# A change to a kernel

A Trainium2 kernel in Tile for eight cores. Each change is traced through the code before it is run; then its result is given, and at the end why.

## The inputs

From the reference program:

~~~python
kernel_name = 'mk_sandwich_d1_jaxref_r8_28b76e'
_drawn_inputs = setup_float32
def setup_float32(seed: int=0):
    np.random.seed(seed)
    _w = jnp.asarray
    def _L0_attn_setup():
        import jax, jax.numpy as jnp
        import numpy as np
        N_HEAD = 32
        ROPE_BASE = 10000.0
        def _rope_cos_sin(T, n_elem, dtype):
            theta = 1.0 / ROPE_BASE ** (jnp.arange(0, n_elem, 2, dtype=dtype) / n_elem)
            seq_idx = jnp.arange(T, dtype=dtype)
            idx_theta = jnp.outer(seq_idx, theta)
            idx_theta2 = jnp.concatenate([idx_theta, idx_theta], axis=-1)
            return (jnp.cos(idx_theta2), jnp.sin(idx_theta2))
        def _apply_rope(x, cos, sin):
            d2 = x.shape[-1] // 2
            rot = jnp.concatenate([-x[..., d2:], x[..., :d2]], axis=-1)
            return x * cos + rot * sin
        key = jax.random.key(0)
        k1, k2, k3, k4 = jax.random.split(key, 4)
        B, T, C = (1, 256, 512)
        s_in = 1.0 / np.sqrt(C)
        return {'x': jax.random.normal(k1, (B, T, C), jnp.float32), 'w_attn': jax.random.normal(k2, (3 * C, C), jnp.float32) * s_in, 'w_proj': jax.random.normal(k3, (C, C), jnp.float32) * s_in, 'adapter_wte': jax.random.normal(k4, (10, C), jnp.float32), 'gating': jnp.ones((1,), jnp.float32)}
    _L0_attn_in = _L0_attn_setup()
    def _L0_ffn_setup():
        import jax, jax.numpy as jnp
        import numpy as np
        D = 512
        F = 1376
        B, S = (4, 256)
        key = jax.random.key(0)
        k_x, k_g, k_u, k_d = jax.random.split(key, 4)
        scale = 0.02
        return {'x': jax.random.normal(k_x, (B, S, D), dtype=jnp.float32), 'W_gate': jax.random.normal(k_g, (F, D), dtype=jnp.float32) * scale, 'W_up': jax.random.normal(k_u, (F, D), dtype=jnp.float32) * scale, 'W_down': jax.random.normal(k_d, (D, F), dtype=jnp.float32) * scale}
    _L0_ffn_in = _L0_ffn_setup()
    _d = {'L0_attn_x': _L0_attn_in['x'], 'L0_attn_w_attn': _L0_attn_in['w_attn'], 'L0_attn_w_proj': _L0_attn_in['w_proj'], 'L0_attn_adapter_wte': _L0_attn_in['adapter_wte'], 'L0_attn_gating': _L0_attn_in['gating'], 'L0_ffn_W_gate': _L0_ffn_in['W_gate'], 'L0_ffn_W_up': _L0_ffn_in['W_up'], 'L0_ffn_W_down': _L0_ffn_in['W_down']}
    _x0 = _d['L0_attn_x']
    _d['L0_attn_x'] = jax.random.normal(jax.random.fold_in(jax.random.key(0), 1), (2, 1024, 512), dtype=_x0.dtype)
    del _x0
    return _d
def setup_float32(seed=0):
    import zlib
    import numpy as np
    out = dict(_drawn_inputs(seed))
    spreads = {}
    factors = {}
    for name, (base, spread) in spreads.items():
        noise = np.random.default_rng([zlib.crc32(name.encode()), seed]).standard_normal(out[name].shape)
        drawn = base * np.exp(spread * noise) if base else spread * noise
        out[name] = jnp.asarray(drawn.astype(out[name].dtype))
    for name, factor in factors.items():
        out[name] = (out[name] * factor).astype(out[name].dtype)
    return out
def setup_inputs():
    return {k: jnp.asarray(v).astype(jnp.bfloat16) for k, v in setup_float32(0).items()}
~~~

## The kernel

This version passes the check below.

~~~python
from contextlib import ExitStack
import numpy as np
import ml_dtypes
import concourse.bass as bass
from concourse import mybir
BF = mybir.dt.bfloat16
F32 = mybir.dt.float32
ACTF = mybir.ActivationFunctionType
ALU = mybir.AluOpType
AX = mybir.AxisListType
T = 1024
C = 512
HD = 16
NH = 8
AT = 10
FH = 688
EXCH = [(0, 512), (512, 512)]
GQ = 256
SAFE = 1e26
def input_shard_spec():
    return {
        "L0_attn_w_proj": (("core_a", "core_b", "hbm"), None),
        "L0_ffn_W_gate": ("core_a", ("core_b", "hbm")),
        "L0_ffn_W_up": ("core_a", ("core_b", "hbm")),
        "L0_ffn_W_down": (("core_a", "core_b", "hbm"), None),
    }
def _constants():
    bf = ml_dtypes.bfloat16
    theta = 1.0 / 10000.0 ** (np.arange(0, HD, 2, dtype=np.float32) / HD)
    ang = np.outer(np.arange(T, dtype=np.float32), theta)
    ang = np.concatenate([ang, ang], axis=1).T
    cos = np.tile(np.cos(ang), (NH, 1)).astype(bf)
    sin = np.tile(np.sin(ang), (NH, 1)).astype(bf)
    rot = np.zeros((128, 128), np.float32)
    for h in range(NH):
        for d in range(8):
            rot[h * HD + d + 8, h * HD + d] = -1.0
            rot[h * HD + d, h * HD + d + 8] = 1.0
    p = np.arange(128)
    pos = p // HD
    head = 4 * (pos // 2 % 2) + 2 * (pos // 4) + pos % 2
    small = np.zeros((128, 32), np.float32)
    for m in range(4):
        small[:, 24 + m] = pos % 4 == m
    for h in range(NH):
        small[:, 8 + h] = head == h
        small[:80, 16 + h] = p[:80] // AT == h
    small[:, 2] = 1e-5
    small[:, 3] = -0.5
    sq = np.concatenate([np.eye(128), rot], axis=1).astype(bf)
    return np.concatenate([cos, sin], axis=1), sq, small
def kernel(tc, ins, outs):
    nc = tc.nc
    pid = nc.partition_id()
    batch = pid // 4
    hg = pid % 4
    trig_np, sq_np, small_np = _constants()
    trig_d = nc.inline_tensor(trig_np, name="trig")
    sq_d = nc.inline_tensor(sq_np, name="sqc")
    small_d = nc.inline_tensor(small_np, name="smallc")
    x = ins["L0_attn_x"]
    w_attn = ins["L0_attn_w_attn"]
    w_proj = ins["L0_attn_w_proj"]
    wte = ins["L0_attn_adapter_wte"]
    gating = ins["L0_attn_gating"]
    Wg = ins["L0_ffn_W_gate"]
    Wu = ins["L0_ffn_W_up"]
    Wd = ins["L0_ffn_W_down"]
    out = outs[0]
    groups = [list(range(8))]
    V, G, A, PE = nc.vector, nc.gpsimd, nc.scalar, nc.tensor
    ET = mybir.EngineType
    st = ExitStack()
    with st:
        cst = st.enter_context(tc.sbuf_pool(name="cst", bufs=1))
        wk = st.enter_context(tc.sbuf_pool(name="wk", bufs=2))
        pS = st.enter_context(tc.psum_pool(name="pS", bufs=2))
        pY = st.enter_context(tc.psum_pool(name="pY", bufs=1))
        pM = st.enter_context(tc.psum_pool(name="pM", bufs=3))
        st.enter_context(tc.manual_schedule(engines={ET.PE, ET.Activation, ET.DVE, ET.SP, ET.Pool}))
        def ctile(shape, dt, name):
            return cst.tile(shape, dt, name=name)
        xres = [ctile([128, C], BF, f"xres{e}") for e in range(2)]
        def load_x(e, eng):
            eng.dma_start(out=xres[e][:], in_=x[:, bass.ds(pid * 64 + 512 * e, 64), :])
        def load_w(i, eng):
            rows = w_attn[bass.ds(hg * 128 + i * C, 128), :]
            eng.dma_start(out=wat[:, i, :], in_=rows)
        sq = ctile([128, 256], BF, "sq")
        small = ctile([128, 32], F32, "small")
        wat = ctile([128, 3, C], BF, "wat")
        trig = ctile([128, 2, T], BF, "trig")
        trig_src = trig_d[:, :].rearrange("p (a t) -> p a t", a=2)
        wte8 = ctile([80, C], BF, "wte8")
        gt = ctile([80, 1], BF, "gt")
        wpn = ctile([64, C], BF, "wpn")
        wdn = ctile([64, 2 * FH], BF, "wdn")
        wdl = ctile([64, 96], BF, "wdl")
        wgu = ctile([128, 2, 6, 128], BF, "wgu")
        load_x(0, nc.sync)
        nc.scalar.dma_start(out=sq[:], in_=sq_d[:, :])
        load_w(0, nc.scalar)
        load_x(1, nc.sync)
        load_w(1, nc.scalar)
        load_w(2, nc.sync)
        nc.gpsimd.dma_start(out=small[:], in_=small_d[:, :])
        nc.scalar.dma_start(out=trig[:, :, 0:512], in_=trig_src[:, :, 0:512])
        nc.sync.dma_start(out=wpn[:], in_=w_proj[:, :])
        nc.sync.dma_start(out=wdn[:], in_=Wd[:, :])
        nc.sync.dma_start(out=wdl[:].rearrange("p (a f) -> p a f", a=2),
                          in_=Wd[:, :].rearrange("p (a f) -> p a f", a=2)[:, :, 640:688])
        for i, w in enumerate((Wg, Wu)):
            nc.sync.dma_start(out=wgu[:, i, 0:5, :], in_=w[0:640, :].rearrange("(t p) c -> p t c", p=128))
            nc.sync.dma_start(out=wgu[0:48, i, 5, :], in_=w[640:688, :])
        nc.sync.dma_start(out=trig[:, :, 512:T], in_=trig_src[:, :, 512:T])
        nc.gpsimd.dma_start(out=wte8[:], in_=wte[None, :, :].broadcast_to([NH, AT, C]))
        nc.gpsimd.dma_start(out=gt[:], in_=gating[None, :].broadcast_to([80, 1]))
        xTr = [ctile([128, 8, 4, 64], BF, f"xTr{e}") for e in range(2)]
        wpdall = ctile([128, 8, 15, 64], BF, "wpdall")
        wgall = ctile([128, 8, 2, FH], BF, "wgall")
        rcs = [ctile([128, 8, nq // 8], BF, f"rc{e}") for e, (q0, nq) in enumerate(EXCH)]
        oalls = [[ctile([128, 8, C], BF, "oall0")], [None, ctile([128, 8, 256], BF, "oall11")]]
        oalls[1][0] = ctile([128, 8, 257], BF, "oall10")
        rcx = [ctile([128, 8, 64], BF, f"rcx{e}") for e in range(2)]
        oallx = [[ctile([128, 8, C], BF, f"oallx{e}")] for e in range(2)]
        shared = [t[:] for t in xTr + [wpdall, wgall] + rcs + oalls[0] + oalls[1] + rcx + oallx[0] + oallx[1]]
        cx = st.enter_context(tc.collective(replica_groups=groups, shared_outs=shared, sems=len(shared)))
        sems = dict(zip([ap.tensor.name for ap in shared], cx.sems))
        incs = {}
        def send(dst, dst_ap, src, **pattern):
            k = dst[:].tensor.name
            incs[k] = cx.remote_dma_broadcast_einops(dst_ap, src, remote_sem=sems[k], **pattern)
        def arrive(dst):
            k = dst[:].tensor.name
            cx.wait_inc(sems[k], incs[k], acquire=[dst[:]])
        A2A = dict(rearrange="R p (S t) -> S p R t")
        AG = dict(repeat="R p f -> S p R f")
        ident = sq[:, 0:128]
        rotT = sq[:, 128:256]
        mhalf = small[:, 3:4]
        wm = ctile([128, 256], BF, "wm")
        V.memset(wm[:], 0.0)
        avb = ctile([80, NH, HD + 1], BF, "avb")
        G.memset(avb[:], 0.0)
        zero = wm[:, 0:128]
        va = ctile([128, 8, NH, 32], BF, "va")
        G.memset(va[:], 1.0)
        wpd = ctile([128, 15, 64], BF, "wpd")
        V.memset(wpd[96:128, 14, :], 0.0)
        junk = ctile([128, 8], BF, "junk")
        A.activation(junk[:], wm[:, 0:8], ACTF.Exp)
        ps = pM.tile([128, 256], F32, name="ps_warm", tag="m")
        for i in range(20):
            PE.matmul(ps[:], wm[:, 0:128], wm[:], start=True, stop=True)
        ycur = {0: pY.tile([128, 2, 256], F32, name="y")}
        started = set()
        def warm(k):
            if ycur:
                ((g, y),) = ycur.items()
            else:
                g, y = None, pY.tile([128, 2, 256], F32, name="y")
            for i in range(k):
                PE.matmul(y[:, 0, :], zero, wm[:], start=g not in started, stop=True, skip_group_check=True)
        def rstd_of(rs, var, n, p=128):
            V.tensor_scalar(rs, var, 1e-5, None, ALU.add)
            G.tensor_tensor(rs, rs, mhalf[0:p, :].broadcast_to([p, n]), ALU.pow)
        waT = ctile([128, 3, 4, 128], BF, "waT")
        def attn_weight(i):
            ps = pM.tile([128, 4, 128], BF, name="ps_wa", tag="m")
            for cc in range(4):
                o = ps[:, cc, :]
                if i < 2:
                    o = o.rearrange("p (r h e) -> p h r e", r=2, h=2)
                PE.transpose(o, wat[:, i, cc * 128:(cc + 1) * 128], ident)
            A.copy(waT[:, i, :, :], ps[:])
        xTs = [ctile([128, 2, 4, 4, 64], BF, f"xTs{e}") for e in range(2)]
        qk = ctile([128, 2, T], BF, "qk")
        kT = ctile([128, 4, T], BF, "kT")
        def stat_rows(src, n):
            s6 = wk.tile([128, 6], F32, name="s6", bufs=4)
            mv = wk.tile([128, 2], F32, name="mvt", bufs=4)
            rs = wk.tile([128, 1], F32, name="rst", bufs=4)
            V.bn_stats(s6[0:n, :], src)
            V.bn_aggr(mv[0:n, :], s6[0:n, :])
            rstd_of(rs[0:n, :], mv[0:n, 1:2], 1, n)
            return mv, rs
        def tokens(e, mv, rs):
            xn = wk.tile([128, C], BF, name="xn")
            V.tensor_scalar(xn[:], xres[e][:], mv[:, 0:1], rs[:], ALU.subtract, ALU.mult)
            for b in range(2):
                ps = pM.tile([128, 4, 64], BF, name="ps_xt", tag="m")
                for cc in range(4):
                    PE.transpose(ps[:, cc, :], xn[64 * b:64 * b + 64, cc * 128:(cc + 1) * 128],
                                 ident[64 * b:64 * b + 64, 64 * b:64 * b + 64])
                (A.copy if b else V.tensor_copy)(
                    xTs[e][:, b, :, :, :], ps[:, None, :, :].broadcast_to([128, 4, 4, 64]))
            send(xTr[e], xTr[e][:].rearrange("p r a t -> p r (a t)"), xTs[e][:].rearrange("p b s a t -> p (b s a t)"),
                 **A2A)
        def quarter(qt, act=False):
            copy = A.copy if act else V.tensor_copy
            xr, r0 = xTr[qt // 2], 4 * (qt % 2)
            sl = slice(qt * 256, qt * 256 + 256)
            ps = pM.tile([128, 2, 256], F32, name="ps_qk", tag="m")
            for i in range(2):
                for cc in range(4):
                    PE.matmul(ps[:, i, :], waT[:, i, cc, :], xr[:, r0:r0 + 4, cc, :], start=cc == 0, stop=cc == 3)
                if i == 0 and not act:
                    yield
            yield
            raw = wk.tile([128, 2, 256], BF, name="raw")
            copy(raw[:], ps[:])
            t1 = wk.tile([128, 2, 256], BF, name="t1")
            t2 = wk.tile([128, 2, 256], BF, name="t2")
            V.tensor_tensor(t1[:], raw[:], trig[:, 0:1, sl].broadcast_to([128, 2, 256]), ALU.mult)
            yield
            ps = pM.tile([128, 2, 256], F32, name="ps_rot", tag="m")
            PE.matmul(ps[:].rearrange("p i t -> p (i t)"), rotT, raw[:].rearrange("p i t -> p (i t)"), start=True,
                      stop=True)
            yield
            V.tensor_tensor(t2[:], ps[:], trig[:, 1:2, sl].broadcast_to([128, 2, 256]), ALU.mult)
            V.tensor_tensor(qk[:, :, sl], t1[:], t2[:], ALU.add)
            for m in range(4):
                V.tensor_scalar(kT[:, m, sl], qk[:, 1, sl], small[:, 24 + m:25 + m], None, ALU.mult)
            yield
            ps = pM.tile([128, 2, NH, HD], F32, name="ps_v", tag="m")
            for t in range(2):
                for cc in range(4):
                    for b in range(2):
                        PE.matmul(ps[64 * b:64 * b + 64, t, :, :], xr[:, r0 + 2 * t + b, cc, :], waT[:, 2, cc, :],
                                  start=cc == 0, stop=cc == 3)
            yield
            copy(va[:, qt * 2:qt * 2 + 2, :, 0:HD], ps[:])
            yield
        akb = ctile([128, NH, AT], BF, "akb")
        def adapter():
            wteT = ctile([128, 4, 80], BF, "wteT")
            ps = pM.tile([128, 4, 80], BF, name="ps_wte", tag="m")
            for cc in range(4):
                PE.transpose(ps[:, cc, :], wte8[:, cc * 128:(cc + 1) * 128], ident[0:80, 0:80])
            A.copy(wteT[:], ps[:])
            yield
            hmg = ctile([80, NH], F32, "hmg")
            V.tensor_scalar(hmg[:], small[0:80, 16:24], gt[:], None, ALU.mult)
            V.tensor_copy(avb[:, :, HD], small[0:80, 16:24])
            ps = pM.tile([128, 512], F32, name="ps_ak", tag="m")
            for cc in range(4):
                PE.matmul(ps[:, 0:AT], waT[:, 1, cc, :], wteT[:, cc, 0:AT], start=cc == 0, stop=cc == 3)
            V.tensor_tensor(akb[:], ps[:, None, 0:AT].broadcast_to([128, NH, AT]),
                            small[:, 8:16].unsqueeze(2).broadcast_to([128, NH, AT]), ALU.mult)
            ps = pM.tile([128, 512], F32, name="ps_av", tag="m")
            for cc in range(4):
                PE.matmul(ps[0:80, 0:128], wteT[:, cc, :], waT[:, 2, cc, :], start=cc == 0, stop=cc == 3)
            V.tensor_tensor(avb[:, :, 0:HD], ps[0:80, 0:128].rearrange("p (h d) -> p h d", h=NH),
                            hmg[:].unsqueeze(2).broadcast_to([80, NH, HD]), ALU.mult)
            yield
        wgT = ctile([128, 2, FH], BF, "wgT")
        wgl = ctile([128, 4, 2, 2, 48], BF, "wgl")
        def chunk_in(c):
            if c < 10:
                f0 = (c // 5) * FH + (c % 5) * 128
                return wdn[:, f0:f0 + 128]
            return wdl[:]
        def wpd_part():
            ps = pM.tile([128, 16, 64], BF, name="ps_wpd", tag="m")
            for cc in range(4):
                PE.transpose(ps[:, cc, :], wpn[:, cc * 128:(cc + 1) * 128], ident[0:64, 0:64])
            for c in range(11):
                np_ = 128 if c < 10 else 96
                PE.transpose(ps[0:np_, 4 + c, :], chunk_in(c), ident[0:64, 0:64])
            V.tensor_copy(wpd[:, 0:14, :], ps[:, 0:14, :])
            V.tensor_copy(wpd[0:96, 14, :], ps[0:96, 14, :])
            send(wpdall, wpdall[:].rearrange("p r a b -> p r (a b)"), wpd[:].rearrange("p a b -> p (a b)"), **AG)
        def wgu_part():
            for i in range(2):
                ps = pM.tile([128, FH], BF, name="ps_wg", tag="m")
                for c in range(6):
                    k = 128 if c < 5 else 48
                    PE.transpose(ps[:, c * 128:c * 128 + k], wgu[0:k, i, c, :], ident[0:k, 0:k])
                yield
                V.tensor_copy(wgT[:, i, :], ps[:])
            send(wgall, wgall[:].rearrange("p r a b -> p r (a b)"), wgT[:].rearrange("p a b -> p (a b)"), **AG)
            yield
        def ffn_arrive():
            arrive(wpdall)
            arrive(wgall)
            G.tensor_copy(wgl[:].rearrange("p g u b f -> p (g u) b f"),
                          wgall[:, :, :, 640:688].rearrange("p (b g) u f -> p (g u) b f", b=2))
        yTs = [ctile([128, nq], BF, f"yT{e}") for e, (q0, nq) in enumerate(EXCH)]
        def width(g, j):
            return GQ if j <= 2 * g else 128
        def scores(g, j, hf):
            n = width(g, j)
            qs = g * GQ + GQ - n
            s = pS.tile([128, 2, 2, 256], F32, name="s")
            for eo in range(2):
                for r in range(2):
                    rr = 64 * r
                    PE.matmul(s[:, r, eo, 0:n], kT[rr:rr + 64, 2 * hf + eo, j * 128:(j + 1) * 128],
                              qk[rr:rr + 64, 0, qs:qs + n], start=eo == 0, stop=True, skip_group_check=True)
            return s
        def expo(g, j, hf, s):
            n = width(g, j)
            pt = wk.tile([128, 4, 256], BF, name="pt", bufs=6)
            A.activation(pt[:, :, 0:n], s[:, :, :, 0:n].rearrange("p a b n -> p (a b) n"), ACTF.Exp, scale=0.25)
            if j >= 2 * g:
                d = pt[:, :, 0:128]
                G.affine_select(d, d, pattern=[[0, 4], [1, 128]], compare_op=ALU.is_ge, fill=0.0, base=0,
                                channel_multiplier=-1)
            return pt
        sums = ctile([128, 4, 2, 2, NH], F32, "sums")
        sums_ok = ctile([128, 128], BF, "sums_ok")
        ones = ctile([128, 1], BF, "ones")
        G.memset(ones[:], 1.0)
        ot1 = ctile([128, 513], BF, "ot1")
        G.memset(ot1[:, 256:257], 1.0)
        def adapter_part(g):
            sa = pM.tile([128, 512], F32, name="sa", tag="m")
            PE.matmul(sa[0:80, 0:GQ], akb[:], qk[:, 0, g * GQ:g * GQ + GQ], start=True, stop=True)
            pa = wk.tile([80, GQ], BF, name="pa")
            A.activation(pa[:], sa[0:80, 0:GQ], ACTF.Exp, scale=float(1.0 / np.sqrt(C)))
            yield
            ya = pM.tile([128, 2, NH, HD + 1], F32, name="ya", tag="m")
            for u in range(2):
                PE.matmul(ya[:, u, :, :].rearrange("p h d -> p (h d)"), pa[:, u * 128:u * 128 + 128],
                          avb[:].rearrange("p h d -> p (h d)"), start=u == 0, stop=True, skip_group_check=True)
            yield
            rda = sums[:, g, 0, :, :]
            V.reciprocal(rda, ya[:, :, :, HD])
            V.tensor_tensor(yad[g][:].rearrange("p u h d -> p (u h) d"),
                            ya[:, :, :, 0:HD].rearrange("p u h d -> p (u h) d"),
                            rda.rearrange("p u h -> p (u h)").unsqueeze(2).broadcast_to([128, 2 * NH, HD]),
                            ALU.mult)
            yield
        def av(g, j, hf, pt):
            n = width(g, j)
            if g not in ycur:
                ycur[g] = pY.tile([128, 2, GQ], F32, name="y")
            y = ycur[g]
            started.add(g)
            for r in range(4):
                PE.matmul(y[32 * r:32 * r + 32, hf, GQ - n:GQ], va[:, j, 4 * hf + r, :], pt[:, r, 0:n],
                          start=j == 0 and hf == 0, stop=True, skip_group_check=True)
        yraw, yad = {}, {}
        yX = [ctile([128, nq], BF, f"yX{e}") for e, (q0, nq) in enumerate(EXCH)]
        def check_sums():
            flat = sums[:].rearrange("p g a u h -> p (g a u h)")
            lim = wk.tile([128, 128], F32, name="lim")
            V.tensor_scalar(lim[:], flat, 1.0 / SAFE, SAFE, ALU.max, ALU.min)
            V.tensor_tensor(sums_ok[:], lim[:], flat, ALU.is_equal)
        def count_sums():
            ps = pM.tile([128, 512], F32, name="ps_ok", tag="m")
            PE.matmul(ps[0:1, 0:128], ones[:], sums_ok[:], start=True, stop=True)
            least = wk.tile([1, 1], F32, name="least")
            V.tensor_reduce(least[:], ps[0:1, 0:128], AX.X, ALU.min)
            V.tensor_scalar(ot1[0:1, 256:257], least[:], 128.0, None, ALU.is_ge)
        def guard():
            ok = ctile([1, 1], mybir.dt.int32, "ok")
            V.tensor_reduce(ok[:], oalls[1][0][0:1, :, 256], AX.X, ALU.min)
            sure = nc.values_load(ok[:], engines=[ET.PE, ET.Activation, ET.DVE, ET.Pool, ET.SP], min_val=0, max_val=1)
            with tc.If(sure < 1):
                for e in range(2):
                    exact(e)
                    send(rcx[e], rcx[e][:], yX[e][:], **A2A)
                for e in range(2):
                    for _ in layer_tail(e, True):
                        pass
        def exact(e):
            for u in range(EXCH[e][1] // 128):
                qt = EXCH[e][0] // 128 + u
                q = slice(qt * 128, qt * 128 + 128)
                K = qt * 128 + 128
                yx = wk.tile([128, NH, HD + 1], F32, name="yx", bufs=1)
                for h in range(NH):
                    r, m = h // 2 % 2, 2 * (h // 4) + h % 2
                    rows = slice(64 * r, 64 * r + 64)
                    sp = pS.tile([128, T], F32, name="sp", tag="s")
                    sx = wk.tile([128, T], F32, name="sx", bufs=1)
                    for k0 in range(0, K, 512):
                        k1 = min(K, k0 + 512)
                        PE.matmul(sp[:, k0:k1], qk[rows, 0, q], kT[rows, m, k0:k1], start=True, stop=True)
                    V.tensor_copy(sx[:, 0:K], sp[:, 0:K])
                    d = sx[:, K - 128:K]
                    G.affine_select(d, d, pattern=[[-1, 128]], compare_op=ALU.is_ge, fill=-3e38, base=0,
                                    channel_multiplier=1)
                    mx = wk.tile([128, 1], F32, name="mx")
                    V.tensor_reduce(mx[:], sx[:, 0:K], AX.X, ALU.max)
                    V.tensor_scalar(mx[:], mx[:], -0.25, None, ALU.mult)
                    px = wk.tile([128, T], BF, name="px", bufs=1)
                    A.activation(px[:, 0:K], sx[:, 0:K], ACTF.Exp, bias=mx[:], scale=0.25)
                    pp = pS.tile([128, 8, 128], BF, name="pp", tag="s")
                    for j in range(qt + 1):
                        PE.transpose(pp[:, j, :], px[:, j * 128:j * 128 + 128], ident)
                    pt = wk.tile([128, 8, 128], BF, name="ptx", bufs=1)
                    V.tensor_copy(pt[:, 0:qt + 1, :], pp[:, 0:qt + 1, :])
                    yo = pS.tile([128, 32], F32, name="yo", tag="s")
                    for j in range(qt + 1):
                        PE.matmul(yo[:], pt[:, j, :], va[:, j, h, :], start=j == 0, stop=j == qt)
                    V.tensor_copy(yx[:, h, :], yo[:, 0:HD + 1])
                rx = wk.tile([128, NH], F32, name="rx")
                V.reciprocal(rx[:], yx[:, :, HD])
                V.tensor_tensor(yx[:, :, 0:HD], yx[:, :, 0:HD], rx[:].unsqueeze(2).broadcast_to([128, NH, HD]), ALU.mult)
                sa = pS.tile([128, NH, AT], F32, name="sax", tag="s")
                PE.matmul(sa[:].rearrange("p h a -> p (h a)"), qk[:, 0, q], akb[:].rearrange("p h a -> p (h a)"),
                          start=True, stop=True)
                ma = wk.tile([128, NH], F32, name="ma")
                V.tensor_reduce(ma[:], sa[:], AX.X, ALU.max)
                da = wk.tile([128, NH, AT], F32, name="da", bufs=1)
                V.tensor_tensor(da[:], sa[:], ma[:].unsqueeze(2).broadcast_to([128, NH, AT]), ALU.subtract)
                pa = wk.tile([128, NH * AT], BF, name="pax")
                A.activation(pa[:], da[:].rearrange("p h a -> p (h a)"), ACTF.Exp, scale=float(1.0 / np.sqrt(C)))
                pq = pS.tile([128, 128], BF, name="pq", tag="s")
                PE.transpose(pq[0:80, :], pa[:], ident)
                pat = wk.tile([80, 128], BF, name="pat")
                V.tensor_copy(pat[:], pq[0:80, :])
                ya = pS.tile([128, NH, HD + 1], F32, name="yax", tag="s")
                PE.matmul(ya[:].rearrange("p h d -> p (h d)"), pat[:], avb[:].rearrange("p h d -> p (h d)"),
                          start=True, stop=True)
                V.reciprocal(rx[:], ya[:, :, HD])
                za = wk.tile([128, NH, HD], F32, name="za", bufs=1)
                V.tensor_tensor(za[:], ya[:, :, 0:HD], rx[:].unsqueeze(2).broadcast_to([128, NH, HD]), ALU.mult)
                yb = wk.tile([128, NH, HD], BF, name="yb")
                V.tensor_tensor(yb[:], yx[:, :, 0:HD], za[:], ALU.add)
                pz = pS.tile([128, 128], BF, name="pz", tag="s")
                PE.transpose(pz[:], yb[:].rearrange("p h d -> p (h d)"), ident)
                V.tensor_copy(yX[e][:, u * 128:u * 128 + 128], pz[:])
        def finish_y(g):
            q0 = g * GQ
            if g < 3:
                yield 1
            raw = yraw.pop(g)
            yp = pM.tile([128, 2, NH, 32], BF, name="yp", tag="m")
            for u in range(2):
                for hf in range(2):
                    PE.transpose(yp[:, u, 4 * hf:4 * hf + 4, :].rearrange("p r d -> p (r d)"),
                                 raw[:, hf, u * 128:u * 128 + 128], ident)
            rd = sums[:, g, 1, :, :]
            yy = wk.tile([128, 2, NH, HD], BF, name="yy")
            V.reciprocal(rd, yp[:, :, :, HD])
            V.tensor_tensor(yy[:].rearrange("p u h d -> p (u h) d"),
                            yp[:, :, :, 0:HD].rearrange("p u h d -> p (u h) d"),
                            rd.rearrange("p u h -> p (u h)").unsqueeze(2).broadcast_to([128, 2 * NH, HD]),
                            ALU.mult)
            V.tensor_tensor(yy[:], yy[:], yad.pop(g)[:], ALU.add)
            if g == 3:
                warm(10)
            yield 1
            ps = pM.tile([128, 2, 128], BF, name="ps_yt", tag="m")
            for u in range(2):
                PE.transpose(ps[:, u, :], yy[:, u, :, :].rearrange("p h d -> p (h d)"), ident)
            for e, (e0, nq) in enumerate(EXCH):
                if e0 <= q0 < e0 + nq:
                    V.tensor_copy(yTs[e][:, q0 - e0:q0 - e0 + GQ], ps[:].rearrange("p u n -> p (u n)"))
                    if q0 + GQ == e0 + nq:
                        send(rcs[e], rcs[e][:], yTs[e][:], **A2A)
                        if g == 3:
                            warm(8)
                        tails.append(layer_tail(e))
            yield
        prog = {}
        def layer_tail(e, again=False):
            q0, nq = EXCH[e]
            t = nq // 8
            n = 2 * t
            fin = again or e == 1
            if not fin:
                yield 2
                ffn_arrive()
            rc = (rcx if again else rcs)[e]
            oall = (oallx if again else oalls)[e]
            arrive(rc)
            ps = pM.tile([128, 512], F32, name="ps_pr", tag="m")
            for cc in range(4):
                for b in range(2):
                    PE.matmul(ps[b * t:(b + 1) * t, :], rc[:, 4 * b + cc, :], wpdall[:, :, cc, :],
                              start=cc == 0, stop=cc == 3)
            mv, rs = stat_rows(ps[0:n, :], n)
            yield 1
            x1 = wk.tile([128, C], F32, name="x1")
            V.scalar_tensor_tensor(x1[:], ps[:], rs[:], xres[e][:], ALU.mult, ALU.add)
            shift = wk.tile([128, 1], F32, name="shift")
            V.tensor_tensor(shift[:], mv[:, 0:1], rs[:], ALU.mult)
            mv, rs = stat_rows(x1[0:n, :], n)
            yield 1
            if fin and not again:
                warm(20)
            x1s = wk.tile([128, C], F32, name="x1s")
            G.tensor_tensor(x1s[:], x1[:], shift[:].broadcast_to([128, C]), ALU.subtract)
            xm = wk.tile([128, C], BF, name="xm")
            V.tensor_scalar(xm[0:n, :], x1[0:n, :], mv[0:n, 0:1], rs[0:n, :], ALU.subtract, ALU.mult)
            yield 1
            if not fin:
                yield 1
            ps = pM.tile([128, 4, 128], BF, name="ps_xt2", tag="m")
            for cc in range(4):
                PE.transpose(ps[:, cc, 0:n], xm[0:n, cc * 128:(cc + 1) * 128], ident[0:n, 0:n])
            x2T = wk.tile([128, 4, 128], BF, name="x2T")
            V.tensor_copy(x2T[:, :, 0:n], ps[:, :, 0:n])
            if fin and not again:
                warm(5)
                check_sums()
            yield 1
            hT = wk.tile([128, 11, 128], BF, name="hT")
            def gate_up(c0, ps, gus=(0, 1)):
                ncn = min(2, 11 - c0)
                np_ = 128 if c0 < 10 else 96
                for gu in gus:
                    for ci in range(ncn):
                        c = c0 + ci
                        for cc in range(4):
                            if c < 10:
                                f0 = (c % 5) * 128
                                lhs = wgall[:, cc + 4 * (c // 5), gu, f0:f0 + 128]
                            else:
                                lhs = wgl[:, cc, gu, :, :].rearrange("p b f -> p (b f)")
                            PE.matmul(ps[0:np_, gu, ci, 0:n], lhs, x2T[:, cc, 0:n], start=cc == 0, stop=cc == 3)
            def silu(c0, ps):
                ncn = min(2, 11 - c0)
                np_ = 128 if c0 < 10 else 96
                sg = wk.tile([128, 2, 128], F32, name="sg")
                A.activation(sg[0:np_, 0:ncn, 0:n], ps[0:np_, 0, 0:ncn, 0:n], ACTF.Silu)
                V.tensor_tensor(hT[0:np_, c0:c0 + ncn, 0:n], sg[0:np_, 0:ncn, 0:n], ps[0:np_, 1, 0:ncn, 0:n], ALU.mult)
            def silu_act(c0, ps):
                ncn = min(2, 11 - c0)
                np_ = 128 if c0 < 10 else 96
                th = wk.tile([128, 2, 128], BF, name="th")
                A.activation(th[0:np_, 0:ncn, 0:n], ps[0:np_, 0, 0:ncn, 0:n], ACTF.Tanh, scale=0.5)
                return th
            def silu_dve(c0, ps, th):
                ncn = min(2, 11 - c0)
                np_ = 128 if c0 < 10 else 96
                sg = wk.tile([128, 2, 128], F32, name="sg")
                V.scalar_tensor_tensor(sg[0:np_, 0:ncn, 0:n], th[0:np_, 0:ncn, 0:n], 1.0, ps[0:np_, 0, 0:ncn, 0:n],
                                       ALU.add, ALU.mult)
                V.scalar_tensor_tensor(hT[0:np_, c0:c0 + ncn, 0:n], sg[0:np_, 0:ncn, 0:n], 0.5,
                                       ps[0:np_, 1, 0:ncn, 0:n], ALU.mult, ALU.mult)
            def down(c0, ps):
                for c in range(c0, min(11, c0 + 2)):
                    np_ = 128 if c < 10 else 96
                    PE.matmul(ps[0:n, :], hT[0:np_, c, 0:n], wpdall[0:np_, :, 4 + c, :], start=c == 0, stop=c == 10)
            def gu_tile():
                return pM.tile([128, 2, 2, 128], F32, name="ps_gu", tag="m")
            if fin:
                pd = pY.tile([128, 512], F32, name="y")
                for c0 in range(0, 14, 2):
                    if c0 < 11:
                        pg = gu_tile()
                        gate_up(c0, pg)
                        silu(c0, pg)
                    if c0 >= 4:
                        down(c0 - 4, pd)
                    if c0 == 2 and not again:
                        count_sums()
                    yield
                down(10, pd)
                ps = pd
            else:
                old = None
                for c0 in range(0, 11, 2):
                    pg = gu_tile()
                    gate_up(c0, pg, (0,))
                    if old:
                        silu_dve(*old)
                    yield
                    gate_up(c0, pg, (1,))
                    old = (c0, pg, silu_act(c0, pg))
                    yield
                silu_dve(*old)
                yield
                ps = pM.tile([128, 512], F32, name="ps_dn", tag="m")
                for c0 in range(0, 11, 2):
                    down(c0, ps)
                    prog[e] = "down" if c0 < 10 else "done"
                    yield
            mv, rs = stat_rows(ps[0:n, :], n)
            yield
            fn = wk.tile([128, C], F32, name="fn")
            cuts = [(0, 256), (256, 512)] if len(oall) == 2 else [(0, 512)]
            ot = wk.tile([128, C], BF, name="ot", bufs=1) if again or e == 0 else ot1
            for k, (c0, c1) in enumerate(cuts):
                V.tensor_scalar(fn[:, c0:c1], ps[:, c0:c1], mv[:, 0:1], rs[:], ALU.subtract, ALU.mult)
                o0 = c0 + 1 if ot is ot1 and c0 else c0
                o1 = o0 + c1 - c0
                V.tensor_tensor(ot[:, o0:o1], fn[:, c0:c1], x1s[:, c0:c1], ALU.add)
                o1 += ot is ot1 and c0 == 0
                send(oall[k], oall[k][:], ot[:, o0:o1], **AG)
            yield 3
            for k, (c0, c1) in enumerate(cuts):
                arrive(oall[k])
                for b in range(2):
                    nc.sync.dma_start(out=out[b, q0:q0 + nq, c0:c1].rearrange("(s i) c -> i s c", s=8),
                                      in_=oall[k][b * t:(b + 1) * t, :, 0:c1 - c0])
            yield
        mv0, rs0 = stat_rows(xres[0][:], 128)
        attn_weight(0)
        mv1, rs1 = stat_rows(xres[1][:], 128)
        warm(6)
        tokens(0, mv0, rs0)
        attn_weight(1)
        warm(4)
        tokens(1, mv1, rs1)
        attn_weight(2)
        wpd_part()
        ada = adapter()
        next(ada)
        warm(4)
        arrive(xTr[0])
        qa, qb = quarter(0, True), quarter(1, True)
        for q in (qa, qb, qa, qa, qa, qb, qb, qa):
            next(q)
        chunks = [(g, j, hf) for g in range(4) for j in range(2 * g + 2) for hf in range(2)]
        first = {g: chunks.index((g, 0, 0)) for g in range(4)}
        last = {g: max(i for i, c in enumerate(chunks) if c[0] == g) for g in range(4)}
        ready = {0, 1}
        def rest():
            arrive(xTr[1])
            yield from wgu_part()
            for qt in range(2, 4):
                yield from quarter(qt)
                ready.add(qt)
        adq, fins, tails, base = [], [], [], [rest()]
        now = [0]
        held = {}
        def step(q):
            while q:
                if held.get(id(q[0]), 0) > now[0]:
                    return False
                try:
                    held[id(q[0])] = now[0] + (next(q[0]) or 0)
                    return True
                except StopIteration:
                    held.pop(id(q.pop(0)), None)
            return False
        def begin(g):
            yraw[g] = wk.tile([128, 2, GQ], BF, name="yraw")
            yad[g] = wk.tile([128, 2, NH, HD], BF, name="yad")
            adq.append(adapter_part(g))
        def ahead(i):
            if i >= len(chunks):
                return
            g = chunks[i][0]
            if i == first[g] and g:
                while g not in ready:
                    step(base)
                begin(g)
            ss[i] = scores(*chunks[i])
        def late(k):
            if k < 0:
                return
            g, j, hf = chunks[k]
            av(g, j, hf, pts.pop(k))
            if k == last[g]:
                V.tensor_copy(yraw[g][:], ycur.pop(g)[:])
                fins.append(finish_y(g))
        def first_tasks():
            next(ada)
            begin(0)
            yield
            next(qa)
            next(qb)
            next(qb)
            yield
            next(qb)
            yield
        ss, pts = {}, {}
        base.insert(0, first_tasks())
        ahead(0)
        pts[0] = expo(*chunks[0], ss.pop(0))
        for i in range(0, len(chunks) + 2, 2):
            ahead(i + 1)
            for k in (i, i + 1):
                if k and k < len(chunks):
                    pts[k] = expo(*chunks[k], ss.pop(k))
            late(i - 2)
            late(i - 1)
            if i == 0:
                step(base)
            step(adq)
            done = step(fins)
            done = step(tails) or step(base) or done
            done = step(base) or step(tails) or done
            if ycur and (i < 8 or not done):
                warm(5 if i == 0 else 3 if i < 8 else 1)
            ahead(i + 2)
            now[0] += 1
        def drain(q, k=99):
            while k and step(q):
                now[0] += 4
                k -= 1
        now[0] += 4
        drain(fins)
        last_tail = [tails.pop()]
        while prog.get(0) is None:
            drain(tails, 1)
        drain(last_tail, 1)
        while prog[0] != "done":
            drain(tails, 1)
        drain(last_tail, 1)
        drain(tails, 1)
        drain(last_tail, 2)
        drain(tails, 1)
        drain(last_tail, 3)
        while tails or last_tail:
            drain(tails, 1)
            drain(last_tail, 1)
        guard()
~~~

## The check

Each version is built for the chip and then run in the instruction-level simulator with its race detector on. The run must end, and the outputs must be finite and agree with the reference within bounds. A version can fail by a data race, a semaphore race, a deadlock, NaN or inf, wrong values, a read of memory that it has not written, or a refusal by the build. The simulator fills memory that was never written with NaN and refuses most reads of bytes that still belong to an earlier tile. Tile gives a tile its slot at its first write; tiles of one tag take their slots in the order in which the code first writes them, while other ready work may be reordered; a deadlock over slots is found when the kernel is built.

## Change 1, to the kernel above

~~~diff
--- before.py
+++ after.py
@@ -14,7 +14,8 @@
 NH = 8
 AT = 10
 FH = 688
-EXCH = [(0, 512), (512, 512)]
+EXCH = [(0, 512), (512, 256), (768, 256)]
+AGAIN = [(0, 512), (512, 512)]
 GQ = 256
 SAFE = 1e26
 def input_shard_spec():
@@ -113,17 +114,21 @@
             nc.sync.dma_start(out=wgu[:, i, 0:5, :], in_=w[0:640, :].rearrange("(t p) c -> p t c", p=128))
             nc.sync.dma_start(out=wgu[0:48, i, 5, :], in_=w[640:688, :])
         nc.sync.dma_start(out=trig[:, :, 512:T], in_=trig_src[:, :, 512:T])
+        xlate = [xres[0]]
+        for e, (q0, nq) in enumerate(EXCH[1:]):
+            xlate.append(ctile([nq // 4, C], BF, f"xlate{e}"))
+            nc.sync.dma_start(out=xlate[-1][:], in_=x[:, bass.ds(pid * (nq // 8) + q0, nq // 8), :])
         nc.gpsimd.dma_start(out=wte8[:], in_=wte[None, :, :].broadcast_to([NH, AT, C]))
         nc.gpsimd.dma_start(out=gt[:], in_=gating[None, :].broadcast_to([80, 1]))
         xTr = [ctile([128, 8, 4, 64], BF, f"xTr{e}") for e in range(2)]
         wpdall = ctile([128, 8, 15, 64], BF, "wpdall")
         wgall = ctile([128, 8, 2, FH], BF, "wgall")
         rcs = [ctile([128, 8, nq // 8], BF, f"rc{e}") for e, (q0, nq) in enumerate(EXCH)]
-        oalls = [[ctile([128, 8, C], BF, "oall0")], [None, ctile([128, 8, 256], BF, "oall11")]]
-        oalls[1][0] = ctile([128, 8, 257], BF, "oall10")
-        rcx = [ctile([128, 8, 64], BF, f"rcx{e}") for e in range(2)]
-        oallx = [[ctile([128, 8, C], BF, f"oallx{e}")] for e in range(2)]
-        shared = [t[:] for t in xTr + [wpdall, wgall] + rcs + oalls[0] + oalls[1] + rcx + oallx[0] + oallx[1]]
+        oalls = [[ctile([nq // 4, 8, C], BF, f"oall{e}")] for e, (q0, nq) in enumerate(EXCH[:-1])]
+        oalls.append([ctile([64, 8, 257], BF, "oall20"), ctile([64, 8, 256], BF, "oall21")])
+        rcx = [ctile([128, 8, nq // 8], BF, f"rcx{e}") for e, (q0, nq) in enumerate(AGAIN)]
+        oallx = [[ctile([nq // 4, 8, C], BF, f"oallx{e}")] for e, (q0, nq) in enumerate(AGAIN)]
+        shared = [t[:] for t in sum([xTr, [wpdall, wgall], rcs] + oalls + [rcx] + oallx, [])]
         cx = st.enter_context(tc.collective(replica_groups=groups, shared_outs=shared, sems=len(shared)))
         sems = dict(zip([ap.tensor.name for ap in shared], cx.sems))
         incs = {}
@@ -311,7 +316,7 @@
         sums_ok = ctile([128, 128], BF, "sums_ok")
         ones = ctile([128, 1], BF, "ones")
         G.memset(ones[:], 1.0)
-        ot1 = ctile([128, 513], BF, "ot1")
+        ot1 = ctile([64, 513], BF, "ot1")
         G.memset(ot1[:, 256:257], 1.0)
         def adapter_part(g):
             sa = pM.tile([128, 512], F32, name="sa", tag="m")
@@ -341,7 +346,7 @@
                 PE.matmul(y[32 * r:32 * r + 32, hf, GQ - n:GQ], va[:, j, 4 * hf + r, :], pt[:, r, 0:n],
                           start=j == 0 and hf == 0, stop=True, skip_group_check=True)
         yraw, yad = {}, {}
-        yX = [ctile([128, nq], BF, f"yX{e}") for e, (q0, nq) in enumerate(EXCH)]
+        yX = [ctile([128, nq], BF, f"yX{e}") for e, (q0, nq) in enumerate(AGAIN)]
         def check_sums():
             flat = sums[:].rearrange("p g a u h -> p (g a u h)")
             lim = wk.tile([128, 128], F32, name="lim")
@@ -355,18 +360,18 @@
             V.tensor_scalar(ot1[0:1, 256:257], least[:], 128.0, None, ALU.is_ge)
         def guard():
             ok = ctile([1, 1], mybir.dt.int32, "ok")
-            V.tensor_reduce(ok[:], oalls[1][0][0:1, :, 256], AX.X, ALU.min)
+            V.tensor_reduce(ok[:], oalls[-1][0][0:1, :, 256], AX.X, ALU.min)
             sure = nc.values_load(ok[:], engines=[ET.PE, ET.Activation, ET.DVE, ET.Pool, ET.SP], min_val=0, max_val=1)
             with tc.If(sure < 1):
-                for e in range(2):
+                for e in range(len(AGAIN)):
                     exact(e)
                     send(rcx[e], rcx[e][:], yX[e][:], **A2A)
-                for e in range(2):
+                for e in range(len(AGAIN)):
                     for _ in layer_tail(e, True):
                         pass
         def exact(e):
-            for u in range(EXCH[e][1] // 128):
-                qt = EXCH[e][0] // 128 + u
+            for u in range(AGAIN[e][1] // 128):
+                qt = AGAIN[e][0] // 128 + u
                 q = slice(qt * 128, qt * 128 + 128)
                 K = qt * 128 + 128
                 yx = wk.tile([128, NH, HD + 1], F32, name="yx", bufs=1)
@@ -385,12 +390,12 @@
                     mx = wk.tile([128, 1], F32, name="mx")
                     V.tensor_reduce(mx[:], sx[:, 0:K], AX.X, ALU.max)
                     V.tensor_scalar(mx[:], mx[:], -0.25, None, ALU.mult)
-                    px = wk.tile([128, T], BF, name="px", bufs=1)
+                    px = wk.tile([128, T], BF, name="px", tag="pt")
                     A.activation(px[:, 0:K], sx[:, 0:K], ACTF.Exp, bias=mx[:], scale=0.25)
                     pp = pS.tile([128, 8, 128], BF, name="pp", tag="s")
                     for j in range(qt + 1):
                         PE.transpose(pp[:, j, :], px[:, j * 128:j * 128 + 128], ident)
-                    pt = wk.tile([128, 8, 128], BF, name="ptx", bufs=1)
+                    pt = wk.tile([128, 8, 128], BF, name="ptx", tag="pt")
                     V.tensor_copy(pt[:, 0:qt + 1, :], pp[:, 0:qt + 1, :])
                     yo = pS.tile([128, 32], F32, name="yo", tag="s")
                     for j in range(qt + 1):
@@ -454,15 +459,16 @@
                         send(rcs[e], rcs[e][:], yTs[e][:], **A2A)
                         if g == 3:
                             warm(8)
-                        tails.append(layer_tail(e))
+                        (tails if e == 0 else tails1).append(layer_tail(e))
             yield
         prog = {}
         def layer_tail(e, again=False):
-            q0, nq = EXCH[e]
+            q0, nq = (AGAIN if again else EXCH)[e]
+            res = (xres if again else xlate)[e]
             t = nq // 8
             n = 2 * t
-            fin = again or e == 1
-            if not fin:
+            fin = again or e == len(EXCH) - 1
+            if e == 0 and not fin:
                 yield 2
                 ffn_arrive()
             rc = (rcx if again else rcs)[e]
@@ -476,15 +482,15 @@
             mv, rs = stat_rows(ps[0:n, :], n)
             yield 1
             x1 = wk.tile([128, C], F32, name="x1")
-            V.scalar_tensor_tensor(x1[:], ps[:], rs[:], xres[e][:], ALU.mult, ALU.add)
+            V.scalar_tensor_tensor(x1[0:n, :], ps[0:n, :], rs[0:n, :], res[:], ALU.mult, ALU.add)
             shift = wk.tile([128, 1], F32, name="shift")
-            V.tensor_tensor(shift[:], mv[:, 0:1], rs[:], ALU.mult)
+            V.tensor_tensor(shift[0:n, :], mv[0:n, 0:1], rs[0:n, :], ALU.mult)
             mv, rs = stat_rows(x1[0:n, :], n)
             yield 1
             if fin and not again:
                 warm(20)
             x1s = wk.tile([128, C], F32, name="x1s")
-            G.tensor_tensor(x1s[:], x1[:], shift[:].broadcast_to([128, C]), ALU.subtract)
+            G.tensor_tensor(x1s[0:n, :], x1[0:n, :], shift[0:n, :].broadcast_to([n, C]), ALU.subtract)
             xm = wk.tile([128, C], BF, name="xm")
             V.tensor_scalar(xm[0:n, :], x1[0:n, :], mv[0:n, 0:1], rs[0:n, :], ALU.subtract, ALU.mult)
             yield 1
@@ -575,14 +581,14 @@
             yield
             fn = wk.tile([128, C], F32, name="fn")
             cuts = [(0, 256), (256, 512)] if len(oall) == 2 else [(0, 512)]
-            ot = wk.tile([128, C], BF, name="ot", bufs=1) if again or e == 0 else ot1
+            ot = wk.tile([128, C], BF, name="ot", bufs=1) if len(oall) == 1 else ot1
             for k, (c0, c1) in enumerate(cuts):
-                V.tensor_scalar(fn[:, c0:c1], ps[:, c0:c1], mv[:, 0:1], rs[:], ALU.subtract, ALU.mult)
+                V.tensor_scalar(fn[0:n, c0:c1], ps[0:n, c0:c1], mv[0:n, 0:1], rs[0:n, :], ALU.subtract, ALU.mult)
                 o0 = c0 + 1 if ot is ot1 and c0 else c0
                 o1 = o0 + c1 - c0
-                V.tensor_tensor(ot[:, o0:o1], fn[:, c0:c1], x1s[:, c0:c1], ALU.add)
+                V.tensor_tensor(ot[0:n, o0:o1], fn[0:n, c0:c1], x1s[0:n, c0:c1], ALU.add)
                 o1 += ot is ot1 and c0 == 0
-                send(oall[k], oall[k][:], ot[:, o0:o1], **AG)
+                send(oall[k], oall[k][:], ot[0:n, o0:o1], **AG)
             yield 3
             for k, (c0, c1) in enumerate(cuts):
                 arrive(oall[k])
@@ -617,7 +623,7 @@
             for qt in range(2, 4):
                 yield from quarter(qt)
                 ready.add(qt)
-        adq, fins, tails, base = [], [], [], [rest()]
+        adq, fins, tails, tails1, base = [], [], [], [], [rest()]
         now = [0]
         held = {}
         def step(q):
@@ -678,6 +684,7 @@
             done = step(fins)
             done = step(tails) or step(base) or done
             done = step(base) or step(tails) or done
+            step(tails1)
             if ycur and (i < 8 or not done):
                 warm(5 if i == 0 else 3 if i < 8 else 1)
             ahead(i + 2)
@@ -688,18 +695,27 @@
                 k -= 1
         now[0] += 4
         drain(fins)
-        last_tail = [tails.pop()]
+        last_tail = [tails1.pop()]
         while prog.get(0) is None:
             drain(tails, 1)
         drain(last_tail, 1)
         while prog[0] != "done":
             drain(tails, 1)
+            drain(tails1, 1)
         drain(last_tail, 1)
         drain(tails, 1)
-        drain(last_tail, 2)
+        drain(tails1, 1)
+        drain(last_tail, 1)
+        while prog.get(1) is None:
+            drain(tails1, 1)
         drain(tails, 1)
-        drain(last_tail, 3)
-        while tails or last_tail:
+        drain(last_tail, 1)
+        while prog[1] != "done":
+            drain(tails1, 1)
+        drain(last_tail, 1)
+        drain(tails1, 1)
+        while tails or tails1 or last_tail:
             drain(tails, 1)
+            drain(tails1, 1)
             drain(last_tail, 1)
         guard()
~~~

### Trace

1. The hunks in order.
 - `EXCH` becomes (0,512), (512,256), (768,256); `AGAIN` keeps the old two.
 - `xlate` adds two [64, C] tiles and two sync DMAs.
 - The shared tiles become rc0..2, oall0, oall1, oall20/21, rcx and oallx: 15 semaphores, formerly 13.
 - `ot1` shrinks to 64 rows, and `yX`, `guard` and `exact` use `AGAIN`.
 - `px` and `ptx` move to tag `pt`.
 - The third exchange gives a third `layer_tail`, queued in `tails1`, with partial rows `0:n`.
 - The main loop steps `tails1`, and the closing drains interleave three tails.

2. Does the residual match the exchanged tokens? A2A `"R p (S t) -> S p R t"` gives core S the tokens q0+32S..q0+32S+31 for nq=256. `x[:, bass.ds(pid * (nq // 8) + q0, nq // 8), :]` loads those 32 rows for both batches, 64 rows in all. The projection writes `ps[b * t:(b + 1) * t, :]`, rows 0:32 and 32:64, so row b*32+i agrees. Under `again`, t=64 and `xres` fits. The residual is right.

3. Are the 32-row outputs legal? Start partitions 0 and 32 are column tiles; the two interleaved accumulation groups sit in one bank but in different quadrants. The Trainium skill's PSUM page clears `has_written` per bank and written quadrant, so `start` for b=1 does not clear b=0. Legal and separate.

4. Unwritten rows: `stat_rows(ps[0:n])` writes rows 0:64 of mv and rs. The x1, shift, x1s, xm, fn and ot lines now all use `0:n`; gate, silu and down use columns `0:n`. The send takes `ot[0:n, o0:o1]`, [64,512] for tail 1, and for tail 2 [64,257] then [64,256]. Column 256 of `ot1` is set by memset and `count_sums`. The output DMAs read rows 0:32 and 32:64 of [64,8,...]. No NaN row is reached.

5. Does tail 1 read `wpdall` and `wgl` before arrival? It skips `ffn_arrive`. With 40 chunks and iterations n=0..20, `late(11)` falls at n=6, so tail 0 is appended at n=8, yields 2, and runs `ffn_arrive` at n=10. `late(23)` falls at n=12; `finish_y(2)` steps at n=12, 13 and 14, so tail 1 starts at n=14. The arrival comes first.

6. Timeline. Tail 0: projection n=10, x1 n=11, x1s n=12, transpose n=14, then two gate steps per iteration over n=15..20, with base empty. Tail 1: projection n=14, x1 n=15, x1s n=16, transpose n=18, `gate_up` c0=0 halves at n=19 and n=20. `late(39)` is at n=20; `drain(fins)` then appends tail 2, and `tails1.pop()` takes it, leaving tail 1.

7. Do the three slots of `m` close a cycle? After n=20 come tail 0's last `silu_dve` and `ps_dn`; then tail 2's `ps_pr`. Live: tail 0's `ps_dn`, tail 2's `ps_pr`, tail 1's pg for c0=0. Tail 1 next writes a new pg and must wait for the old one. The old one is freed by `silu_dve(*old)` on Vector, which needs only the finished old pg and its tanh, not the new matmul. So PE waits for Vector, and Vector can go on. The middle trip (c0=4) repeats this. Tail 2's `ps_pr` is released at its x1 step, before tail 1 reaches `ps_dn`. Tail 0's `ps_dn` is then freed by fn before tail 2's `ps_xt2`. At n=20 `yp` takes the third slot and is freed by yy before tail 0's next pg. No cycle.

8. `x1s` has two slots and now three tails. Tail 2's write on GpSimd is issued in the drain before tail 0's `V.tensor_tensor(ot...)`, the last reader of tail 0's x1s. Does Vector need anything later from GpSimd first? Between them Vector has tail 2's xm, whose rs was powered earlier, tail 1's `silu_dve` steps, and tail 0's fn. Tail 0's final `stat_rows`, with its pow on GpSimd, is emitted by `drain(tails, 1)` just before tail 2's x1s step. Tail 1's stats were at n=14 and n=15. So GpSimd waits, Vector reaches ot, and the slot is freed.

9. Other two-slot tags. hT of tail 2 follows tail 0's "done". x2T of tail 2 follows tail 0's last gate. x1, shift and xm of tail 0 are dead by then. th: tail 0's c0=10 and tail 1's c0=0 are the two live; tail 0's is consumed before tail 1's next. `ot` has one slot: tail 1's write waits for tail 0's send, which depends only on tail 0's ot. mv and rs have four slots and suffice.

10. Drain loops: `drain` adds 4 to `now`, and the greatest yield is 3, so no hold stops it. `prog[1]` is set by tail 1 itself, so `while prog.get(1) is None` ends.

11. `warm` after group 3 uses pY; tail 2's warms precede `pd`, and tail 1 never warms. pY holds one tile at a time.

12. Space. Growth: xlate 2048, oalls 24592 against 16400, so +8192; px and ptx give back 4096. Net about +6144. Summing cst gives about 152,160 bytes (wgall 22016, wpdall 15360, oalls 24592, oallx 16384, xTr, xTs and kT 8192 each, the rest small). wk gives about 60,260 (pt 12288, hT 5632, sx, x1, x1s and fn 4096 each). The total is about 212,420. The Trainium skill's SBUF page gives roughly 208 KiB, 212,992 bytes, usable. It fits by under 600 bytes; any bytes the collective context takes are not printed.

13. Tag `pt`: px is 1024 bf16, 2048 bytes, as are pt and ptx. At most px and ptx are live together, inside the `If`, after every attention pt is consumed. Even two slots suffice. How the builder treats a tag given `bufs=6` once and no count later is not shown.

14. Semaphores: each shared tile has its own, with one send and one arrival; rcx and oallx stay inside the conditional. No wait can be met by another's increments.

15. Nothing found fails with certainty. The riskiest new access is tail 2's x1s write, closed by tail 0's ot line not needing later GpSimd work. The remaining risk is the narrow SBUF total and the shared tag. The forecast is a pass.

Verdict before the run: it passes the check (chance of passing: 69 in 100).

### Result

The version was refused by the build.

~~~text
AssertionError: In a pool, same tags must have the same bufs, align_bytes and offset, but bufs 2 != 6 or align_bytes 32 != 32 or offset None != None for pt
~~~

## Trying a fix

The message says that tiles of one tag in a pool must ask for the same bufs, and for tag pt it met 2 and 6; align_bytes is 32 on both sides and offset None on both, so only bufs differs. In `expo`, `pt` is asked for with `bufs=6`, and its tag defaults to its name. Change 1 retagged `px` and `ptx` in `exact` from `bufs=1` under their own names to `tag="pt"` with no count, so they take the default 2 of pool `wk`. Step 13 left open how the builder treats that. Each of the two calls has to state 6. Lowering `expo` to 2 would cut the attention pipeline, and separate tags would give back the space saved. The other shared tags, m, s, y and sg, state no count anywhere, and `s6`, `mvt`, `rst` and `ot` each state theirs consistently.

~~~diff
--- before.py
+++ after.py
@@ -391,10 +391,10 @@
                     V.tensor_reduce(mx[:], sx[:, 0:K], AX.X, ALU.max)
                     V.tensor_scalar(mx[:], mx[:], -0.25, None, ALU.mult)
-                    px = wk.tile([128, T], BF, name="px", tag="pt")
+                    px = wk.tile([128, T], BF, name="px", tag="pt", bufs=6)
                     A.activation(px[:, 0:K], sx[:, 0:K], ACTF.Exp, bias=mx[:], scale=0.25)
                     pp = pS.tile([128, 8, 128], BF, name="pp", tag="s")
                     for j in range(qt + 1):
                         PE.transpose(pp[:, j, :], px[:, j * 128:j * 128 + 128], ident)
-                    pt = wk.tile([128, 8, 128], BF, name="ptx", tag="pt")
+                    pt = wk.tile([128, 8, 128], BF, name="ptx", tag="pt", bufs=6)
                     V.tensor_copy(pt[:, 0:qt + 1, :], pp[:, 0:qt + 1, :])
                     yo = pS.tile([128, 32], F32, name="yo", tag="s")
~~~

All three calls of tag pt then state 6. Each tile is 2048 bytes, so the tag stays at 12288 and the patch adds no space. Left are risks that the refusal hid: a recount gives about 212,400 bytes of about 212,800, close enough for an uncounted reservation to break, and the order of the three tails over the slots of m and `x1s` is now built for the first time. Both were traced as fitting, so a pass is likelier. Chance of passing: 77 in 100.

The patched version passed the check.

The run confirms that the three requests for tag `pt` now agree, and that the space and the slots of the three tails build. It does not show whether the inputs ever entered `tc.If(sure < 1)`, where `px` and `ptx` are used, and the patched version was not run on a chip. The patch cures the fault for the check. It gives up no overlap and no part of the change, and the code shows no other place to mend.

## Why change 1 failed

In one pool, the tiles of a tag share one set of slots, so the build requires every request on that tag to carry the same count. An omitted `bufs` is not inherited from the tag's other requests; it falls back to the pool's own value. Before the change `px` and `ptx` carried `bufs=1` under tags of their own, so nothing had to match.

On a chip. The build refuses this version, so no program exists and nothing reaches a chip.

The trace in hindsight. Step 13 reached the deciding place and left it open: "How the builder treats a tag given `bufs=6` once and no count later is not shown". The sentence before it, "Even two slots suffice", settles slot pressure but not whether the requests agree. The kernel's other shared tags offered a comparison: every `tag="m"` tile in `pM` and every `tag="s"` tile in `pS` leaves `bufs` out, so each tag carries one count. The change was the first to mix two counts under one tag. Step 15 kept the tag only as a remaining risk.

The counts in steps 5 and 6 hold: groups 1, 2 and 3 end at chunks 11, 23 and 39, so `late(11)`, `late(23)` and `late(39)` run at n=6, n=12 and n=20. Step 12's total agrees with a recount of the printed tiles, and the patched version, with the same tile sizes and six slots for `pt`, shows that the space fits.

To carry over. When a change moves a tile onto another tile's tag in the same pool, write down the effective `bufs` of every request on that tag, with the pool's own value wherever it is omitted, and check that they are equal. The message asks the same of `align_bytes` and `offset`.
